# A change to a kernel

A Trainium2 kernel in raw Bass. Each change is traced through the code before it is run; then its result is given, and at the end why.

## The inputs

From the reference program:

~~~python
kernel_name = 'mk_vit_tower_d2_tok_img4096_r4_d197e6'
~~~

The reference program's inputs, by name, type and shape:

~~~text
x: float32 [32, 64, 64, 2]
L0_tok_A_abslog: float32 [64, 64]
L0_tok_A_phase: float32 [64, 64]
L0_attn_Wq: float32 [1024, 1024]
L0_attn_Wk: float32 [1024, 1024]
L0_attn_Wv: float32 [1024, 1024]
L0_attn_Wo: float32 [1024, 1024]
L0_ffn_w_idx: int32 [1024, 1024]
L0_ffn_absmax: float32 [16384]
L0_ffn_bias: float32 [1024]
L1_attn_W_in: float32 [4096, 1024]
L1_attn_conv_w: float32 [2048, 4]
L1_attn_conv_b: float32 [2048]
L1_attn_Wx: float32 [96, 2048]
L1_attn_dt_ln_w: float32 [64]
L1_attn_b_ln_w: float32 [16]
L1_attn_c_ln_w: float32 [16]
L1_attn_Wdt: float32 [2048, 64]
L1_attn_dt_bias: float32 [2048]
L1_attn_A: float32 [2048, 16]
L1_attn_D_param: float32 [2048]
L1_attn_W_out: float32 [1024, 2048]
L1_ffn_W_base: float32 [1024, 1024]
L1_ffn_b_base: float32 [1024]
L1_ffn_W_router: float32 [8, 1024]
L1_ffn_A: float32 [8, 16, 1024]
L1_ffn_B: float32 [8, 1024, 16]
~~~

## The kernel

This version passes the check below. Parts that the changes do not touch are left out, as marked.

~~~python
from contextlib import ExitStack
import numpy as np
import concourse.bass as bass
from concourse import mybir
F32 = mybir.dt.float32
F32R = mybir.dt.float32r
BF16 = mybir.dt.bfloat16
I32 = mybir.dt.int32
ALU = mybir.AluOpType
ACT = mybir.ActivationFunctionType
AXX = mybir.AxisListType.X
P = 128
NSEQ, S, E = 32, 64, 1024
NMODE = 64
KC = E // P
NB = 8
NBLK = NSEQ // NB
T = NB * S
DI = 2048
DC = DI // P
NST, RDT, TAPS = 16, 64, 4
PRM = RDT + 2 * NST
NEXP, RANK = 8, 16
LORA_SCALE = 2.0
PI = float(np.pi)
# ... lines 26 to 29 left out
QKV0, WO0, FFN0, WIN0, GATE0, WOUT0, LA0, LB0, BASE0, NSTRIP = 0, 24, 32, 40, 56, 72, 88, 89, 90, 98
RAW = 2
SPL = 4
AHEAD = 3
G = NST // 2
NQ = NST // 4
XT = T // P
RING = 3
CCOL = {}
def constants():
    cols, at = [], 0
    def put(name, a):
        nonlocal at
        a = np.asarray(a, np.float32).reshape(P, -1)
        CCOL[name] = (at, a.shape[1])
        at += a.shape[1]
        cols.append(a)
# ... lines 47 to 53 left out
    ang = np.tile(np.repeat(ang, 2, axis=0), (2, 1))
# ... lines 55 to 70 left out
    put("t32", np.tile(np.arange(32), (P, 1)))
    put("t32x32", np.tile(32 * np.arange(32), (P, 1)))
# ... lines 73 to 76 left out
    put("tie", np.tile(np.tile(np.arange(NEXP, 0, -1), T // P), (P, 1)))
    return np.concatenate(cols, 1)
CONST_ARRAY = constants()
NCONST = CONST_ARRAY.shape[1]
TURN_HI, TURN_LO = 6.28125, 2 * PI - 6.28125
PI_IN = 3.1415925
LN_EXP = "natural_log_exp_and_others"
ROUND = 12582912.0
TAB_SIN, TAB_A, TAB_E, TAB_STEPS = [8, 16, 24, 32], 47, 49, 75
def bf16_parts(x):
    parts, rest = [], np.float32(x)
    for _ in range(3):
        bits = int(rest.view(np.uint32))
        top = np.uint32((bits + 0x7FFF + ((bits >> 16) & 1)) & 0xFFFF0000).view(np.float32)
        parts.append(float(top))
        rest = np.float32(rest - top)
    assert float(rest) == 0.0
    return parts
def code_parts(code):
    return [(n, p) for n, p in enumerate(bf16_parts(code)) if p != 0.0]
CODES = [(i, c) for i, c in enumerate(NF4) if c != 0.0]
MASKS = 6
HALF = KC * P // 2
def strip_use(i0, jj, n):
    return i0 // n + jj * (4 // n)
class Own:
    def __init__(self, eng, sem, start=0):
        self.eng, self.sem, self.start, self.n = eng, sem, start, 0
    def link(self, ins):
        self.n += 1
        ins.then_inc(self.sem, 1)
        self.eng.wait_ge(self.sem, self.start + self.n)
def tower(nc, ins, out, nblk=NBLK, stop=9):
    with ExitStack() as ctx:
        def sem(name):
            return ctx.enter_context(nc.semaphore(name))
        def sb(name, shape, dt=F32, c=ctx):
            return c.enter_context(nc.sbuf_tensor("sb_" + name, shape, dt))
        h0 = nc.dram_tensor("h_after_tok", [NBLK, P, KC, T], F32, kind="Internal").ap()
        w_ffn = nc.dram_tensor("w_ffn_dequantized", [KC, P, KC * P], F32, kind="Internal").ap()
        gates = nc.dram_tensor("gates", [NBLK, DC, P, T], F32, kind="Internal").ap()
# ... lines 118 to 121 left out
        conv = sb("conv", [P, DC, TAPS + 3])
        bias = sb("bias", [P, KC, 2])
        lnw = sb("lnw", [P, 1])
        def C(name, a=0, n=None):
            c0, w = CCOL[name]
            return cst[:, c0 + a:c0 + (w if n is None else a + n)]
# ... lines 128 to 155 left out
        with ExitStack() as c:
            xc = sb("xc", [P, KC, T], F32, c)
            xh = sb("xh", [P, KC, T], F32R, c)
            xl = sb("xl", [P, KC, T], F32R, c)
            ah = sb("ah", [P, KC, T], F32R, c)
            al = sb("al", [P, KC, T], F32R, c)
            with ExitStack() as c2:
                qc = sb("qc", [P, T], F32, c2)
                qs = sb("qs", [P, T], F32, c2)
                kc = sb("kc", [P, T], F32, c2)
                ks = sb("ks", [P, T], F32, c2)
                vf = sb("vf", [P, T], F32, c2)
                vT = sb("vT", [P, T], F32, c2)
# ... lines 169 to 173 left out
                sq = sb("sq", [P, 2, T], F32, c2)
                tA = sb("tA", [P, T], F32, c2)
                tB = sb("tB", [P, T], F32, c2)
                cv = sb("cv", [P, 2, NB, S], F32, c2)
                rt = sb("rt", [P, 8, 32], F32, c2)
# ... lines 179 to 206 left out
        psg = ctx.enter_context(nc.psum_tensor("psg", [P, 4, 512], F32))
        psx = ctx.enter_context(nc.psum_tensor("psx", [P, 4, 512], F32))
# ... lines 209 to 226 left out
        s_wh, s_wl, s_strip = sem("s_wh"), sem("s_wl"), sem("s_strip")
        s_h = sem("s_h")
        s_out = sem("s_out")
        s_upd = sem("s_upd")
        s_mean, s_xc, s_sq, s_squ = sem("s_mean"), sem("s_xc"), sem("s_sq"), sem("s_squ")
        s_r0, s_xn, s_xh, s_xl = sem("s_r0"), sem("s_xn"), sem("s_xh"), sem("s_xl")
        s_act = sem("s_act")
        s_qk, s_perm, s_rot, s_logit = sem("s_qk"), sem("s_perm"), sem("s_rot"), sem("s_logit")
        s_ein, s_exp, s_prob, s_ptm, s_ptc = sem("s_ein"), sem("s_exp"), sem("s_prob"), sem("s_ptm"), sem("s_ptc")
        s_vT, s_vtm = sem("s_vT"), sem("s_vtm")
        s_v, s_pv, s_ao, s_ah, s_al = sem("s_v"), sem("s_pv"), sem("s_ao"), sem("s_ah"), sem("s_al")
        s_conv, s_u, s_gt = sem("s_conv"), sem("s_u"), sem("s_gt")
# ... lines 239 to 247 left out
        s_part, s_fin = sem("s_part"), sem("s_fin")
        s_fx = sem("s_fx")
        s_settle = sem("s_settle")
        s_own = {n: sem(f"s_own_{n}") for n in ("norm", "soft", "conv", "prm", "sp", "y", "route")}
        s_dm, s_sp, s_sp1, s_sp2, s_dlt = sem("s_dm"), sem("s_sp"), sem("s_sp1"), sem("s_sp2"), sem("s_dlt")
        s_dA, s_w, s_scan, s_p, s_acc, s_y = sem("s_dA"), sem("s_w"), sem("s_scan"), sem("s_p"), sem("s_acc"), sem("s_y")
        s_xsh, s_xsl = sem("s_xsh"), sem("s_xsl")
# ... lines 255 to 261 left out
        CR_STRIP, CR_WL, CR_UPD, CR_CONV, CR_U, CR_GT = 1, 2, 4, 4, 2, 4
        CR_F, CR_MK = 2, 16
        CR_DM, CR_DLT, CR_SCAN, CR_Y = 2, 1, 2, 2
        block = ctx.enter_context(nc.Block())
        LNU = 4 * KC
        def strip_done(b, i):
            return b * NSTRIP + i + 1 + CR_STRIP
        def settle(eng):
            eng.sem_inc(s_settle, 1)
        def loop(eng, n):
            settle(eng)
            return eng.Fori(0, n)
        def filter_tables_act(act):
            for t in range(4):
                act.wait_ge(s_tab, TAB_SIN[t])
                act.activation(tab[:, t, :, :], tab[:, t, :, :], ACT.Sin, bias=0.0).then_inc(s_tabA, 1)
            act.wait_ge(s_tab, TAB_A)
            act.activation(gco[:, 0:2, :], gco[:, 0:2, :], ACT.Sin).then_inc(s_tabA, 1)
            act.wait_ge(s_tab, TAB_E)
            act.activation(etab[:, :, :, :], etab[:, :, :, :], ACT.Exp).then_inc(s_tabA, 1)
            act.activation(gco[:, 2, :], mode[:, 0, :], ACT.Exp).then_inc(s_tabA, 1)
# ... lines 283 to 294 left out
            def load_dq(m, q):
                sp.dma_start(dqi[:, q, :], ins["w_idx"][m, :, q * HALF:(q + 1) * HALF]).then_inc(s_dqi[q], 16)
                sp.dma_start(dqa[:, q, :], ins["absmax"][m, :, q * HALF:(q + 1) * HALF]).then_inc(s_dqi[q], 16)
            def store_dq(m, q):
                sp.wait_ge(s_dq, m * 2 + q + 1)
                sp.dma_start(w_ffn[m, :, q * HALF:(q + 1) * HALF], dqw[:, q, :]).then_inc(s_dqw[q], 16)
# ... lines 301 to 314 left out
            def strips(b, i0, n4, src, s0):
                with loop(sp, n4) as jj:
                    for q in range(4):
                        i = i0 + q
                        sp.wait_ge(s_wl, b * NSTRIP + jj * 4 + (i - RAW) + 1 + CR_WL)
                        sp.dma_start(raw[:, i % RAW, :, :].rearrange("p k c -> p (k c)"), src[jj * 4 + (s0 + q)]
                                     ).then_inc(s_raw[i % RAW], 16)
# ... lines 322 to 374 left out
                    ins_ = pool.tensor_scalar(dg[:, n, part, :], C("ident"), value, None, ALU.mult)
# ... lines 376 to 384 left out
            def split(b, i0, jj=0):
                i = b * NSTRIP + jj * 4 + i0
                pool.wait_ge(s_wh, i + 1)
                pool.tensor_tensor(wl[:, i0 % SPL, :, :], raw[:, i0 % RAW, :, :],
                                   wh[:, i0 % SPL, :, :].bitcast(F32), ALU.subtract).then_inc(s_wl, 1)
            def splits(b, i0, i1):
                for i in range(i0, i1):
                    split(b, i)
            def split_loop(b, i0, n4):
                with loop(pool, n4) as jj:
                    for q in range(4):
                        split(b, i0 + q, jj)
# ... lines 397 to 423 left out
        def _(act):
            A = act.activation
# ... lines 426 to 439 left out
            def split(b, i0, jj=0):
                act.wait_ge(s_raw[i0 % RAW], 16 * (b * (NSTRIP // RAW) + strip_use(i0, jj, RAW) + 1))
                if i0 < 4:
                    act.wait_ge(s_strip, b * NSTRIP + CR_STRIP)
                else:
                    act.wait_ge(s_strip, strip_done(b, jj * 4 + (i0 - SPL)))
                A(wh[:, i0 % SPL, :, :], raw[:, i0 % RAW, :, :], ACT.Copy).then_inc(s_wh, 1)
            def norm(b, L):
                for k in range(KC):
                    act.wait_ge(s_xc, b * LNU + L * KC + k + 1)
                    if k >= 2:
                        act.wait_ge(s_squ, b * LNU + L * KC + k - 1)
                    A(sq[:, k % 2, :], xc[:, k, :], ACT.Square).then_inc(s_sq, 1)
                act.wait_ge(s_squ, b * LNU + L * KC + KC)
                own = Own(act, s_act, b * U_ACT + min(L, 3) + L // 3)
                own.link(A(tA[:, :], psx[:, 1, :], ACT.Ln, bias=C("eps_ln")))
                A(tB[:, :], tA[:, :], ACT.Exp, scale=-0.5).then_inc(s_r0, 1)
                for k in range(KC):
                    act.wait_ge(s_xn, b * LNU + L * KC + k + 1)
                    A(xh[:, k, :], xc[:, k, :], ACT.Copy).then_inc(s_xh, 1)
            U_ACT = 4 + 1
            act.wait_ge(s_h0, 16 * NBLK)
            with act.Fori(0, nblk) as b:
                act.preload_act_table_set(LN_EXP)
                if stop >= 2:
# ... lines 465 to 467 left out
                    for j in range(KC + 1):
# ... lines 469 to 480 left out
                        if j >= 1:
                            act.wait_ge(s_ao, b * KC + j)
                            A(ah[:, j - 1, :], ao[:, :, :].rearrange("p b s -> p (b s)"), ACT.Copy).then_inc(s_ah, 1)
                        if j < KC:
                            split(b, 3 * j + 5)
                            act.wait_ge(s_strip, strip_done(b, 3 * j + 2))
                            A(vT[:, :], psg[:, 2, :], ACT.Copy).then_inc(s_vT, 1)
                            act.wait_ge(s_vtm, b * KC + j + 1)
                            if j >= 1:
                                act.wait_ge(s_pv, b * KC + j)
                            A(vf[:, :], psg[:, 2, :], ACT.Copy).then_inc(s_v, 1)
                    with loop(act, 2) as jj:
                        for q in range(4):
# ... lines 494 to 509 left out
                if stop >= 4:
# ... lines 511 to 519 left out
                    with loop(act, DC // 4) as jj:
                        for q in range(4):
                            m = jj * 4 + q
                            split(b, GATE0 + AHEAD + q, jj)
                            act.wait_ge(s_strip, strip_done(b, m + GATE0))
                            act.wait_ge(s_gst[q % 2], (b * (DC // 2) + jj * 2 + q // 2) * 16 + 16)
                            A(gt[:, q % 2, :], psg[:, q, :], ACT.Silu).then_inc(s_gt, 1)
                            act.wait_ge(s_gt, b * DC + m + 1 + CR_GT)
# ... lines 528 to 558 left out
                    def transposed(m):
                        act.wait_ge(s_tr, b * DC + m + 1)
                        if m >= 2:
                            act.wait_ge(s_ur, b * DC * G + (m - 1) * G)
                        A(duT[:, m % 2, :], psg[:, 3, :], ACT.Copy).then_inc(s_duT, 1)
                    def diagonal(m):
                        act.wait_ge(s_y, b * DC + m - 1 + CR_Y)
                        A(dgD[:, m % 2, :], C("ident"), ACT.Copy, scale=conv[:, m, TAPS + 2:TAPS + 3]).then_inc(s_dgD, 1)
                    def parts(m):
                        act.wait_ge(s_acc, b * DC * NQ + m * NQ + NQ)
                        if m >= 1:
                            act.wait_ge(s_fin, b * DC + m)
                        for r in range(2):
                            ins_ = A(twin[:, r, :], psg[:, r, :], ACT.Copy)
                        ins_.then_inc(s_part, 1)
                    def decay(m, k):
                        act.wait_ge(s_dlt, b * DC + m + 1 + CR_DLT)
                        if m * NQ + k >= RING:
                            act.wait_ge(s_scan, b * DC * G + m * G + 2 * k + 2 - 2 * RING + CR_SCAN)
                        for n in range(4):
                            ins_ = A(dA[:, (m * NQ + k) % RING, :, n, 1:S], dlt[:, m % 2, :].rearrange("p (b s) -> p b s", b=NB)[:, :, 1:S],
                                     ACT.Exp, scale=a_sb[:, m * NST + 4 * k + n:m * NST + 4 * k + n + 1])
                        ins_.then_inc(s_dA, 1)
# ... lines 582 to 622 left out
        def _(pe):
# ... lines 624 to 644 left out
            def strip(b, i0, jj, bank, X, Xl, start=True, stop_=True, k0=0):
                pe.wait_ge(s_wl, b * NSTRIP + jj * 4 + i0 + 1 + CR_WL)
                s_ = i0 % SPL
                n = 0
                for w_, x_ in ((wh, X), (wl, X), (wh, Xl)):
                    for k in range(KC):
                        ins_ = mm(psg[:, bank, :], w_[:, s_, k, :], x_[:, k0 + k, :],
                                  start=start and n == 0, stop=stop_ and n == 3 * KC - 1)
                        n += 1
                return ins_.then_inc(s_strip, 1)
            def normed(b, L):
                return (lambda k: pe.wait_ge(s_xh, b * LNU + L * KC + k + 1),
                        lambda k: pe.wait_ge(s_xl, b * LNU + L * KC + k + 1))
            def strip_pair(b, i0, jj, banks, X, Xl, ready, one_chunk=False):
                for s in range(2):
                    pe.wait_ge(s_wl, b * NSTRIP + jj * 4 + i0 + s + 1 + CR_WL)
                    for k in range(KC):
                        kk = k + (KC * s if one_chunk else 0)
                        if s == 0 or one_chunk:
                            ready[0](kk)
                        for n, w_ in enumerate((wh, wl)):
                            mm(psg[:, banks[s], :], w_[:, (i0 + s) % SPL, k, :], X[:, kk, :],
                               start=(k == 0 and n == 0 and not (one_chunk and s)), stop=False)
                for s in range(2):
                    for k in range(KC):
                        kk = k + (KC * s if one_chunk else 0)
                        if s == 0 or one_chunk:
                            ready[1](kk)
                        ins_ = mm(psg[:, banks[s], :], wh[:, (i0 + s) % SPL, k, :], Xl[:, kk, :],
                                  start=False, stop=(k == KC - 1 and not (one_chunk and not s)))
                    ins_.then_inc(s_strip, 1)
            def norm(b, L):
                if L == 0:
                    pe.wait_ge(s_h, 16 * b + 16)
                    for k in range(KC):
                        ins_ = mm(psx[:, 0, :], C("mean"), h[:, k, :], start=(k == 0), stop=(k == KC - 1))
                else:
                    pe.wait_ge(s_hs, (3 * b + L) * (KC + 1))
                    ins_ = mm(psx[:, 0, :], C("mean"), hs[:, :], start=True, stop=True)
                ins_.then_inc(s_mean, 1)
                for k in range(KC):
                    pe.wait_ge(s_sq, b * LNU + L * KC + k + 1)
                    mm(psx[:, 1, :], C("mean"), sq[:, k % 2, :], start=(k == 0), stop=(k == KC - 1)).then_inc(s_squ, 1)
            def upd(b, n):
                pe.wait_ge(s_upd, b * 40 + n + CR_UPD)
            def out_loop(b, i0, p, X, Xl, ready=None):
                with loop(pe, 2) as jj:
                    for q in range(4):
                        if ready and q < 2:
                            if q == 0:
                                upd(b, 8 * p + jj * 4 + 1 - 3)
                                strip_pair(b, i0, jj, (0, 1), X, Xl, ready)
                            continue
                        upd(b, 8 * p + jj * 4 + q - 3)
                        strip(b, i0 + q, jj, q, X, Xl)
            with pe.Fori(0, nblk) as b:
                if stop >= 2:
                    norm(b, 0)
                    for j in range(KC + 1):
                        if j < KC:
                            if j >= 1:
                                pe.wait_ge(s_qk, b * 16 + 2 * j - 1)
                                strip(b, 3 * j, 0, 0, xh, xl)
                            else:
                                strip_pair(b, 0, 0, (0, 1), xh, xl, normed(b, 0))
                        if j >= 1:
                            pe.wait_ge(s_prob, b * KC + j)
                            for t in range(4):
# ... lines 713 to 731 left out
                        if j < KC:
# ... lines 733 to 754 left out
                            ins_.then_inc(s_vtm, 1)
                    out_loop(b, WO0, 0, ah, al, (lambda k: pe.wait_ge(s_ah, b * KC + k + 1),
                                                 lambda k: pe.wait_ge(s_al, b * KC + k + 1)))
                if stop >= 3:
                    norm(b, 1)
                    out_loop(b, FFN0, 1, xh, xl, normed(b, 1))
                if stop >= 4:
                    norm(b, 2)
                    with loop(pe, DC // 4) as jj:
                        pe.wait_ge(s_conv, b * DC + jj * 4 + 1 - 3 + CR_CONV)
                        strip_pair(b, WIN0, jj, (0, 1), xh, xl, normed(b, 2))
                        for q in (2, 3):
                            pe.wait_ge(s_conv, b * DC + jj * 4 + q - 3 + CR_CONV)
                            strip(b, WIN0 + q, jj, q, xh, xl)
                    with loop(pe, DC // 4) as jj:
                        for q in range(4):
                            pe.wait_ge(s_conv, (b + 1) * DC + CR_CONV)
                            pe.wait_ge(s_gt, b * DC + jj * 4 + q - 3 + CR_GT)
                            strip(b, GATE0 + q, jj, q, xh, xl)
# ... lines 774 to 783 left out
                    def tokens(a, i):
                        return a.rearrange("p (j t e) -> p j t e", j=2, e=2)[:, i // 2, :, i % 2]
# ... lines 786 to 789 left out
                    def delta(m):
                        if m >= 1:
                            pe.wait_ge(s_dlt, b * DC + m + CR_DLT)
                        if m >= 3:
                            pe.wait_ge(s_y, b * DC + m - 2 + CR_Y)
                        pe.wait_ge(s_wdt[m % 2], 16 * (b * (DC // 2) + m // 2 + 1))
                        mm(psg[:, 2, :], wdt[:, m % 2, :], xs[0:RDT, :], start=True, stop=True).then_inc(s_dm, 1)
# ... lines 797 to 803 left out
                    def transposes(m):
                        pe.wait_ge(s_dlt, b * DC + m + 1 + CR_DLT)
                        if m == 0:
                            pe.wait_ge(s_dgB, b + 1)
                        else:
                            pe.wait_ge(s_duT, b * DC + m)
                        for i in range(XT):
                            ins_ = pe.transpose(psg[:, 3, i * P:(i + 1) * P], tokens(du[:, :], i), C("ident"))
                        ins_.then_inc(s_tr, 1)
# ... lines 813 to 839 left out
                    def finals(m, busy):
                        if busy:
                            pe.wait_ge(s_dlt, b * DC + m + 3 + CR_DLT)
                        pe.wait_ge(s_dgD, b * DC + m + 1)
                        mm(psg[:, 2, :], dgD[:, m % 2, :], u[:, m, :], start=True, stop=False)
                        pe.wait_ge(s_part, b * DC + m + 1)
                        for r in range(2):
                            ins_ = mm(psg[64 * r:64 * r + 64, 2, :], C("fold"), twin[:, r, :], start=False, stop=True)
                        ins_.then_inc(s_fin, 1)
                    def sums_due(step):
                        if step >= 0:
                            m, at = step // G, step % G
                            sums(m, at // 2, at % 2)
# ... lines 853 to 884 left out
                if stop >= 5:
                    norm(b, 3)
                    pe.wait_ge(s_wl, b * NSTRIP + LA0 + 1 + CR_WL)
                    for k in range(KC):
                        pe.wait_ge(s_xh, b * LNU + 3 * KC + k + 1)
                        for n, w_ in enumerate((wh, wl)):
                            mm(psg[:, 0, :], w_[:, LA0 % SPL, k, :], xh[:, k, :], start=(k == 0 and n == 0), stop=False)
                    settle(pe)
                    for t in range(T // P):
                        for k in range(KC):
                            ins_ = mm(psx[:, 2, t * NEXP:(t + 1) * NEXP], xc[:, k, t * P:(t + 1) * P], wr[:, k, :],
                                      start=(k == 0), stop=(k == KC - 1))
                    ins_.then_inc(s_rout, 1)
                    for k in range(KC):
                        pe.wait_ge(s_xl, b * LNU + 3 * KC + k + 1)
                        ins_ = mm(psg[:, 0, :], wh[:, LA0 % SPL, k, :], xl[:, k, :], start=False, stop=(k == KC - 1))
                    ins_.then_inc(s_strip, 1)
                    pe.wait_ge(s_w16, b + 1)
                    for t in range(T // P):
                        ins_ = pe.transpose(psx[:, 1, t * P:(t + 1) * P], w16[:, t, :], C("ident"))
                    ins_.then_inc(s_wTm, 1)
# ... lines 906 to 917 left out
        def _(v):
# ... lines 919 to 940 left out
            def reduce_turns(dst, ang, tmp, cols):
                own.link(ts(tmp, ang, 1.0 / (2 * PI), C("phase", cols, 1), ALU.mult, ALU.add))
                own.link(ts(tmp, tmp, ROUND, None, ALU.add))
                own.link(ts(tmp, tmp, ROUND, None, ALU.subtract))
                own.link(stt(dst, tmp, -TURN_HI, ang, ALU.mult, ALU.add))
                own.link(stt(dst, tmp, -TURN_LO, dst, ALU.mult, ALU.add))
                own.link(ts(dst, dst, C("phase_rad", cols, 1), None, ALU.add))
                own.link(ts(dst, dst, PI_IN, -PI_IN, ALU.min, ALU.max))
# ... lines 949 to 1021 left out
                    v.wait_ge(s_dqi[q], jj * 32 + 32)
                    v.wait_ge(s_dqw[q], jj * 16 + 16)
                    tt(dqw[:, q, :], psx[:, q, :], dqa[:, q, :], ALU.mult).then_inc(s_dq, 1)
            def newton(own, var, eps, r0, tmp):
                own.link(stt(tmp, var, eps, r0, ALU.add, ALU.mult))
                own.link(tt(tmp, tmp, r0, ALU.mult))
                own.link(ts(tmp, tmp, -0.5, 1.5, ALU.mult, ALU.add))
                own.link(tt(r0, r0, tmp, ALU.mult))
            def norm(b, L):
                v.wait_ge(s_mean, 4 * b + L + 1)
                for k in range(KC):
                    tt(xc[:, k, :], h[:, k, :], psx[:, 0, :], ALU.subtract).then_inc(s_xc, 1)
                v.wait_ge(s_r0, 4 * b + L + 1)
                newton(Own(v, s_own["norm"], b * 16 + L * 4), psx[:, 1, :], C("eps_ln"), tB[:, :], tA[:, :])
                for k in range(KC):
                    tt(xc[:, k, :], xc[:, k, :], tB[:, :], ALU.mult).then_inc(s_xn, 1)
                for k in range(KC):
                    v.wait_ge(s_xn, b * LNU + L * KC + k + 1)
                    v.wait_ge(s_xh, b * LNU + L * KC + k + 1)
                    tt(xl[:, k, :], xc[:, k, :], xh[:, k, :].bitcast(F32), ALU.subtract).then_inc(s_xl, 1)
            def hk(m):
                return h[:, bass.ds(m, 1), :].rearrange("p o t -> p (o t)")
            def start_sum(b, L):
                settle(v)
                v.memset(hs[:, :], 0.0).then_inc(s_hs, 1)
            def add_to_sum(b, L, m):
                v.wait_ge(s_upd, b * 40 + (L - 1) * 8 + m + 1 + CR_UPD)
                v.wait_ge(s_hs, (3 * b + L - 1) * (KC + 1) + m + 1)
                tt(hs[:, :], hs[:, :], hk(m), ALU.add).then_inc(s_hs, 1)
            def add_loop(b, i0, which, L=None):
                if L is not None:
                    start_sum(b, L)
                with loop(v, 2) as jj:
                    for q in range(4):
                        m = jj * 4 + q
                        v.wait_ge(s_strip, strip_done(b, m + i0))
                        if which is None:
                            tt(hk(m), hk(m), psg[:, q, :], ALU.add).then_inc(s_upd, 1)
                        else:
                            stt(hk(m), psg[:, q, :], bias[:, bass.ds(m, 1), which:which + 1].rearrange("p o t -> p (o t)"),
                                hk(m), ALU.add, ALU.add).then_inc(s_upd, 1)
                        if L is not None:
                            add_to_sum(b, L, m)
            def over_b(name, lo=0, hi=P):
                return C(name)[lo:hi, :].unsqueeze(1).to_broadcast([hi - lo, NB, S])
            with v.Fori(0, nblk) as b:
                if stop >= 2:
                    v.wait_ge(s_h, 16 * b + 16)
                    norm(b, 0)
                    for j in range(KC + 1):
# ... lines 1072 to 1089 left out
                        if j < KC:
                            for t, (xcos, xsin) in enumerate(((qc, qs), (kc, ks))):
                                v.wait_ge(s_strip, strip_done(b, 3 * j + t))
                                if j >= 1:
                                    v.wait_ge(s_perm, b * 16 + 2 * j - 1 + t)
                                src = psg[:, t, :].rearrange("p (b s) -> p b s", b=NB)
                                tt(xcos[:, :].rearrange("p (b s) -> p b s", b=NB), src, over_b("cos"), ALU.mult)
                                tt(xsin[:, :].rearrange("p (b s) -> p b s", b=NB), src, over_b("sin"), ALU.mult
                                   ).then_inc(s_qk, 1)
                        if j >= 1:
                            v.wait_ge(s_pv, b * KC + j)
# ... lines 1101 to 1111 left out
                        if j >= 1:
                            v.wait_ge(s_ah, b * KC + j)
                            v.wait_ge(s_ao, b * KC + j)
                            tt(al[:, j - 1, :], ao[:, :, :].rearrange("p b s -> p (b s)"), ah[:, j - 1, :].bitcast(F32),
                               ALU.subtract).then_inc(s_al, 1)
                    add_loop(b, WO0, None, 1)
                if stop >= 3:
                    v.wait_ge(s_upd, b * 40 + 8 + CR_UPD)
                    norm(b, 1)
                    add_loop(b, FFN0, 0, 2)
                if stop >= 4:
                    v.wait_ge(s_upd, b * 40 + 16 + CR_UPD)
                    norm(b, 2)
                    with loop(v, DC // 4) as jj:
                        for q in range(4):
                            m = jj * 4 + q
                            own = Own(v, s_own["conv"], b * 3 * DC + m * 3)
                            x = psg[:, q, :].rearrange("p (b s) -> p b s", b=NB)
                            y = cv[:, q % 2, :, :]
                            def tap(k):
                                return conv[:, bass.ds(m, 1), k:k + 1].rearrange("p o t -> p (o t)")
                            v.wait_ge(s_strip, strip_done(b, m + WIN0))
                            v.wait_ge(s_u, b * DC + m - 1 + CR_U)
                            own.link(ts(y, x, tap(3), None, ALU.mult))
                            for d in (1, 2, 3):
                                ins_ = stt(y[:, :, d:S], x[:, :, 0:S - d], tap(3 - d), y[:, :, d:S], ALU.mult, ALU.add)
                                if d < 3:
                                    own.link(ins_)
                            ins_.then_inc(s_conv, 1)
                    v.wait_ge(s_prmA, b + 1)
                    own = Own(v, s_own["prm"], b * 4)
                    newton(own, psx[0:PRM, 1, :], C("eps_rms")[0:PRM, :], tB[0:PRM, :], tA[0:PRM, :])
                    stt(xs[0:PRM, :], psx[0:PRM, 0, :], lnw[0:PRM, :], tB[0:PRM, :], ALU.mult, ALU.mult).then_inc(s_xs, 1)
                    v.wait_ge(s_xsh, b + 1)
                    tt(xsl[0:PRM, :], xs[0:PRM, :], xsh[0:PRM, :].bitcast(F32), ALU.subtract).then_inc(s_xsl, 1)
                    v.wait_ge(s_bt, b + 1)
                    for i in range(XT):
# ... lines 1149 to 1159 left out
                    def soft_sum(m):
                        x = psg[:, 2, :]
                        own = Own(v, s_own["sp"], b * 3 * DC + m * 3)
                        v.wait_ge(s_sp1, b * DC + m + 1)
                        own.link(stt(x, spt[:, 1, :], 1.0, x, ALU.subtract, ALU.subtract))
                        own.link(tt(x, dlt[:, m % 2, :], x, ALU.subtract))
                    def drive_sum(m):
                        x = psg[:, 2, :]
                        own = Own(v, s_own["sp"], b * 3 * DC + m * 3 + 2)
                        v.wait_ge(s_sp2, b * DC + m + 1)
                        if m >= 1:
                            v.wait_ge(s_tr, b * DC + m)
                        own.link(tt(dlt[:, m % 2, :], spt[:, 0, :], x, ALU.add))
                        tt(du[:, :], dlt[:, m % 2, :], u[:, m, :], ALU.mult).then_inc(s_dlt, 1)
                    def gated(m):
                        v.wait_ge(s_fin, b * DC + m + 1)
                        v.wait_ge(s_gin[m % 2], 16 * (b * (DC // 2) + m // 2 + 1))
                        tt(u[:, m, :], psg[:, 2, :], gin[:, m % 2, :], ALU.mult).then_inc(s_y, 1)
                    def scan(m, g):
                        k, j = g // 2, g % 2
                        v.wait_ge(s_ur, b * DC * G + m * G + g + 1)
                        if j == 0:
                            v.wait_ge(s_dA, b * DC * NQ + m * NQ + k + 1)
                            if m * NQ + k >= RING:
                                v.wait_ge(s_acc, b * DC * NQ + m * NQ + k + 1 - RING)
                        x = (m * NQ + k) % RING
                        v.tensor_tensor_scan(wst[:, x, 4 * j:4 * j + 4, :, :].rearrange("p b n s -> p (b n s)"),
                                             dA[:, x, 4 * j:4 * j + 4, :, :].rearrange("p b n s -> p (b n s)"),
                                             psx[:, 2 * j:2 * j + 2, :].rearrange("p a t -> p (a t)"), 0.0,
                                             ALU.mult, ALU.add).then_inc(s_scan, 1)
# ... lines 1190 to 1212 left out
                if stop >= 5:
                    v.wait_ge(s_upd, b * 40 + 24 + CR_UPD)
                    norm(b, 3)
                    own = Own(v, s_own["route"], b * 19)
                    def by_e(a):
                        return a.rearrange("p (t e) -> p t e", e=NEXP)
                    def spread(a):
                        return a.unsqueeze(2).to_broadcast([P, T // P, NEXP])
                    lg, o1, o2, l2 = (rt[:, n, :] for n in range(4))
                    m1, m2, ex, pick = rt[:, 4, 0:4], rt[:, 4, 4:8], rt[:, 5, 0:4], rt[:, 5, 4:8]
                    r1, r2 = rt[:, 6, 0:4], rt[:, 6, 4:8]
                    v.wait_ge(s_rout, b + 1)
                    own.link(v.tensor_copy(lg, psx[:, 2, 0:T // P * NEXP]))
                    for x, top, one in ((lg, m1, o1), (l2, m2, o2)):
                        own.link(v.tensor_reduce(top, by_e(x), AXX, ALU.max))
                        own.link(tt(by_e(one), by_e(x), spread(top), ALU.is_equal))
# ... lines 1229 to 1239 left out
                    own.link(tt(by_e(o1), by_e(o1), spread(r1), ALU.mult))
                    own.link(tt(by_e(o2), by_e(o2), spread(r2), ALU.mult))
                    own.link(tt(o1, o1, o2, ALU.add))
                    assert own.n == 19, own.n
                    v.tensor_copy(w16[:, :, :].rearrange("p t (e r) -> p t e r", r=RANK),
                                  by_e(o1).unsqueeze(3).to_broadcast([P, T // P, NEXP, RANK])).then_inc(s_w16, 1)
                    v.wait_ge(s_wT, b + 1)
                    v.wait_ge(s_strip, strip_done(b, LA0))
                    tt(wT[:, :], wT[:, :], psg[:, 0, :], ALU.mult).then_inc(s_hw, 1)
                    v.wait_ge(s_hw, b + 1)
                    v.wait_ge(s_hwh, b + 1)
                    tt(hwl[:, :], wT[:, :], hwh[:, :].bitcast(F32), ALU.subtract).then_inc(s_hwl, 1)
                    for m in range(KC):
                        if m < KC - 1:
# ... lines 1254 to 1260 left out
def strips_of(wT):
    i, o = wT.shape
    a = wT.reshape(i // (KC * P), KC, P, o // P, P).transpose(3, 0, 2, 1, 4)
    return a.reshape(o // P, i // (KC * P), P, KC * P)
# ... lines 1265 to 1273 left out
    conv = np.concatenate([n["L1_attn_conv_w"], n["L1_attn_conv_b"][:, None], n["L1_attn_dt_bias"][:, None],
                           n["L1_attn_D_param"][:, None]], 1)
# ... lines 1276 to 1290 left out
def kernel(**inputs):
# ... lines 1292 to 1295 left out
    for name, a in laid_out(inputs).items():
        a = np.ascontiguousarray(a)
        arrays[f"in_{name}"] = a
        aps[name] = nc.dram_tensor(f"in_{name}", a.shape, mybir.dt.from_np(a.dtype), kind="ExternalInput").ap()
    out = nc.dram_tensor("out_0", (NBLK, P, KC, T), F32, kind="ExternalOutput").ap()
# ... lines 1301 to 1305 left out
~~~

## The check

Each version is built for the chip and then run in the instruction-level simulator with its race detector on. The run must end, and the outputs must be finite and agree with the reference within bounds. A version can fail by a data race, a semaphore race, a deadlock, NaN or inf, wrong values, a read of memory that it has not written, or a refusal by the build. The simulator fills memory that was never written with NaN and refuses most reads of bytes that still belong to an earlier tile.

## Change 1, to the kernel above

~~~diff
--- before.py
+++ after.py
@@ -159,6 +159,9 @@
             xl = sb("xl", [P, KC, T], F32R, c)
             ah = sb("ah", [P, KC, T], F32R, c)
             al = sb("al", [P, KC, T], F32R, c)
+            rstd = sb("rstd", [P, T], F32, c)
+            rcos = sb("rcos", [P, NB, S], F32, c)
+            rsin = sb("rsin", [P, NB, S], F32, c)
             with ExitStack() as c2:
                 qc = sb("qc", [P, T], F32, c2)
                 qs = sb("qs", [P, T], F32, c2)
@@ -229,7 +232,8 @@
         s_out = sem("s_out")
         s_upd = sem("s_upd")
         s_mean, s_xc, s_sq, s_squ = sem("s_mean"), sem("s_xc"), sem("s_sq"), sem("s_squ")
-        s_r0, s_xn, s_xh, s_xl = sem("s_r0"), sem("s_xn"), sem("s_xh"), sem("s_xl")
+        s_r0, s_xh, s_xl = sem("s_r0"), sem("s_xh"), sem("s_xl")
+        s_rstd, s_rT, s_gr = sem("s_rstd"), sem("s_rT"), sem("s_gr")
         s_act = sem("s_act")
         s_qk, s_perm, s_rot, s_logit = sem("s_qk"), sem("s_perm"), sem("s_rot"), sem("s_logit")
         s_ein, s_exp, s_prob, s_ptm, s_ptc = sem("s_ein"), sem("s_exp"), sem("s_prob"), sem("s_ptm"), sem("s_ptc")
@@ -248,7 +252,7 @@
         s_part, s_fin = sem("s_part"), sem("s_fin")
         s_fx = sem("s_fx")
         s_settle = sem("s_settle")
-        s_own = {n: sem(f"s_own_{n}") for n in ("norm", "soft", "conv", "prm", "sp", "y", "route")}
+        s_own = {n: sem(f"s_own_{n}") for n in ("norm", "soft", "conv", "scale", "prm", "sp", "y", "route")}
         s_dm, s_sp, s_sp1, s_sp2, s_dlt = sem("s_dm"), sem("s_sp"), sem("s_sp1"), sem("s_sp2"), sem("s_dlt")
         s_dA, s_w, s_scan, s_p, s_acc, s_y = sem("s_dA"), sem("s_w"), sem("s_scan"), sem("s_p"), sem("s_acc"), sem("s_y")
         s_xsh, s_xsl = sem("s_xsh"), sem("s_xsl")
@@ -264,6 +268,7 @@
         CR_DM, CR_DLT, CR_SCAN, CR_Y = 2, 1, 2, 2
         block = ctx.enter_context(nc.Block())
         LNU = 4 * KC
+        SCALES = 3 + 2 * KC
         def strip_done(b, i):
             return b * NSTRIP + i + 1 + CR_STRIP
         def settle(eng):
@@ -447,6 +452,7 @@
             def norm(b, L):
                 for k in range(KC):
                     act.wait_ge(s_xc, b * LNU + L * KC + k + 1)
+                    A(xh[:, k, :], xc[:, k, :], ACT.Copy).then_inc(s_xh, 1)
                     if k >= 2:
                         act.wait_ge(s_squ, b * LNU + L * KC + k - 1)
                     A(sq[:, k % 2, :], xc[:, k, :], ACT.Square).then_inc(s_sq, 1)
@@ -454,9 +460,6 @@
                 own = Own(act, s_act, b * U_ACT + min(L, 3) + L // 3)
                 own.link(A(tA[:, :], psx[:, 1, :], ACT.Ln, bias=C("eps_ln")))
                 A(tB[:, :], tA[:, :], ACT.Exp, scale=-0.5).then_inc(s_r0, 1)
-                for k in range(KC):
-                    act.wait_ge(s_xn, b * LNU + L * KC + k + 1)
-                    A(xh[:, k, :], xc[:, k, :], ACT.Copy).then_inc(s_xh, 1)
             U_ACT = 4 + 1
             act.wait_ge(s_h0, 16 * NBLK)
             with act.Fori(0, nblk) as b:
@@ -483,8 +486,6 @@
                             A(ah[:, j - 1, :], ao[:, :, :].rearrange("p b s -> p (b s)"), ACT.Copy).then_inc(s_ah, 1)
                         if j < KC:
                             split(b, 3 * j + 5)
-                            act.wait_ge(s_strip, strip_done(b, 3 * j + 2))
-                            A(vT[:, :], psg[:, 2, :], ACT.Copy).then_inc(s_vT, 1)
                             act.wait_ge(s_vtm, b * KC + j + 1)
                             if j >= 1:
                                 act.wait_ge(s_pv, b * KC + j)
@@ -521,7 +522,7 @@
                         for q in range(4):
                             m = jj * 4 + q
                             split(b, GATE0 + AHEAD + q, jj)
-                            act.wait_ge(s_strip, strip_done(b, m + GATE0))
+                            act.wait_ge(s_gr, b * DC + m + 1)
                             act.wait_ge(s_gst[q % 2], (b * (DC // 2) + jj * 2 + q // 2) * 16 + 16)
                             A(gt[:, q % 2, :], psg[:, q, :], ACT.Silu).then_inc(s_gt, 1)
                             act.wait_ge(s_gt, b * DC + m + 1 + CR_GT)
@@ -655,7 +656,10 @@
             def normed(b, L):
                 return (lambda k: pe.wait_ge(s_xh, b * LNU + L * KC + k + 1),
                         lambda k: pe.wait_ge(s_xl, b * LNU + L * KC + k + 1))
-            def strip_pair(b, i0, jj, banks, X, Xl, ready, one_chunk=False):
+            def stat(b, L, k):
+                pe.wait_ge(s_sq, b * LNU + L * KC + k + 1)
+                mm(psx[:, 1, :], C("mean"), sq[:, k % 2, :], start=(k == 0), stop=(k == KC - 1)).then_inc(s_squ, 1)
+            def strip_pair(b, i0, jj, banks, X, Xl, ready, one_chunk=False, L=None):
                 for s in range(2):
                     pe.wait_ge(s_wl, b * NSTRIP + jj * 4 + i0 + s + 1 + CR_WL)
                     for k in range(KC):
@@ -665,6 +669,8 @@
                         for n, w_ in enumerate((wh, wl)):
                             mm(psg[:, banks[s], :], w_[:, (i0 + s) % SPL, k, :], X[:, kk, :],
                                start=(k == 0 and n == 0 and not (one_chunk and s)), stop=False)
+                        if s == 0 and L is not None:
+                            stat(b, L, k)
                 for s in range(2):
                     for k in range(KC):
                         kk = k + (KC * s if one_chunk else 0)
@@ -682,18 +688,15 @@
                     pe.wait_ge(s_hs, (3 * b + L) * (KC + 1))
                     ins_ = mm(psx[:, 0, :], C("mean"), hs[:, :], start=True, stop=True)
                 ins_.then_inc(s_mean, 1)
-                for k in range(KC):
-                    pe.wait_ge(s_sq, b * LNU + L * KC + k + 1)
-                    mm(psx[:, 1, :], C("mean"), sq[:, k % 2, :], start=(k == 0), stop=(k == KC - 1)).then_inc(s_squ, 1)
             def upd(b, n):
                 pe.wait_ge(s_upd, b * 40 + n + CR_UPD)
-            def out_loop(b, i0, p, X, Xl, ready=None):
-                with loop(pe, 2) as jj:
+            def out_loop(b, i0, p, X, Xl, ready=None, L=None):
+                for jj in range(2):
                     for q in range(4):
-                        if ready and q < 2:
+                        if ready and q < 2 and jj == 0:
                             if q == 0:
-                                upd(b, 8 * p + jj * 4 + 1 - 3)
-                                strip_pair(b, i0, jj, (0, 1), X, Xl, ready)
+                                upd(b, 8 * p + 1 - 3)
+                                strip_pair(b, i0, 0, (0, 1), X, Xl, ready, L=L)
                             continue
                         upd(b, 8 * p + jj * 4 + q - 3)
                         strip(b, i0 + q, jj, q, X, Xl)
@@ -706,7 +709,7 @@
                                 pe.wait_ge(s_qk, b * 16 + 2 * j - 1)
                                 strip(b, 3 * j, 0, 0, xh, xl)
                             else:
-                                strip_pair(b, 0, 0, (0, 1), xh, xl, normed(b, 0))
+                                strip_pair(b, 0, 0, (0, 1), xh, xl, normed(b, 0), L=0)
                         if j >= 1:
                             pe.wait_ge(s_prob, b * KC + j)
                             for t in range(4):
@@ -757,15 +760,16 @@
                                                  lambda k: pe.wait_ge(s_al, b * KC + k + 1)))
                 if stop >= 3:
                     norm(b, 1)
-                    out_loop(b, FFN0, 1, xh, xl, normed(b, 1))
+                    out_loop(b, FFN0, 1, xh, xl, normed(b, 1), 1)
                 if stop >= 4:
                     norm(b, 2)
-                    with loop(pe, DC // 4) as jj:
-                        pe.wait_ge(s_conv, b * DC + jj * 4 + 1 - 3 + CR_CONV)
-                        strip_pair(b, WIN0, jj, (0, 1), xh, xl, normed(b, 2))
-                        for q in (2, 3):
-                            pe.wait_ge(s_conv, b * DC + jj * 4 + q - 3 + CR_CONV)
-                            strip(b, WIN0 + q, jj, q, xh, xl)
+                    for m in range(DC):
+                        if m == 0:
+                            pe.wait_ge(s_conv, b * DC + 1 - 3 + CR_CONV)
+                            strip_pair(b, WIN0, 0, (0, 1), xh, xl, normed(b, 2), L=2)
+                        if m >= 2:
+                            pe.wait_ge(s_conv, b * DC + m - 3 + CR_CONV)
+                            strip(b, WIN0 + m, 0, m % 4, xh, xl)
                     with loop(pe, DC // 4) as jj:
                         for q in range(4):
                             pe.wait_ge(s_conv, (b + 1) * DC + CR_CONV)
@@ -889,6 +893,7 @@
                         pe.wait_ge(s_xh, b * LNU + 3 * KC + k + 1)
                         for n, w_ in enumerate((wh, wl)):
                             mm(psg[:, 0, :], w_[:, LA0 % SPL, k, :], xh[:, k, :], start=(k == 0 and n == 0), stop=False)
+                        stat(b, 3, k)
                     settle(pe)
                     for t in range(T // P):
                         for k in range(KC):
@@ -899,6 +904,10 @@
                         pe.wait_ge(s_xl, b * LNU + 3 * KC + k + 1)
                         ins_ = mm(psg[:, 0, :], wh[:, LA0 % SPL, k, :], xl[:, k, :], start=False, stop=(k == KC - 1))
                     ins_.then_inc(s_strip, 1)
+                    pe.wait_ge(s_rstd, b + 1)
+                    for t in range(T // P):
+                        ins_ = mm(psx[:, 3, t:t + 1], rstd[:, t * P:(t + 1) * P], C("ident", 0, 1), start=True, stop=True)
+                    ins_.then_inc(s_rT, 1)
                     pe.wait_ge(s_w16, b + 1)
                     for t in range(T // P):
                         ins_ = pe.transpose(psx[:, 1, t * P:(t + 1) * P], w16[:, t, :], C("ident"))
@@ -1022,23 +1031,33 @@
                     v.wait_ge(s_dqi[q], jj * 32 + 32)
                     v.wait_ge(s_dqw[q], jj * 16 + 16)
                     tt(dqw[:, q, :], psx[:, q, :], dqa[:, q, :], ALU.mult).then_inc(s_dq, 1)
-            def newton(own, var, eps, r0, tmp):
+            def newton(own, var, eps, r0, tmp, r):
                 own.link(stt(tmp, var, eps, r0, ALU.add, ALU.mult))
                 own.link(tt(tmp, tmp, r0, ALU.mult))
                 own.link(ts(tmp, tmp, -0.5, 1.5, ALU.mult, ALU.add))
-                own.link(tt(r0, r0, tmp, ALU.mult))
+                own.link(tt(r, r0, tmp, ALU.mult))
             def norm(b, L):
+                def low(k):
+                    v.wait_ge(s_xh, b * LNU + L * KC + k + 1)
+                    tt(xl[:, k, :], xc[:, k, :], xh[:, k, :].bitcast(F32), ALU.subtract).then_inc(s_xl, 1)
                 v.wait_ge(s_mean, 4 * b + L + 1)
                 for k in range(KC):
                     tt(xc[:, k, :], h[:, k, :], psx[:, 0, :], ALU.subtract).then_inc(s_xc, 1)
+                    if k >= 2:
+                        low(k - 2)
+                low(KC - 2)
+                low(KC - 1)
                 v.wait_ge(s_r0, 4 * b + L + 1)
-                newton(Own(v, s_own["norm"], b * 16 + L * 4), psx[:, 1, :], C("eps_ln"), tB[:, :], tA[:, :])
-                for k in range(KC):
-                    tt(xc[:, k, :], xc[:, k, :], tB[:, :], ALU.mult).then_inc(s_xn, 1)
-                for k in range(KC):
-                    v.wait_ge(s_xn, b * LNU + L * KC + k + 1)
-                    v.wait_ge(s_xh, b * LNU + L * KC + k + 1)
-                    tt(xl[:, k, :], xc[:, k, :], xh[:, k, :].bitcast(F32), ALU.subtract).then_inc(s_xl, 1)
+                newton(Own(v, s_own["norm"], b * 16 + L * 4), psx[:, 1, :], C("eps_ln"), tB[:, :], tA[:, :], rstd[:, :])
+                if L == 0:
+                    r = rstd[:, :].rearrange("p (b s) -> p b s", b=NB)
+                    own = Own(v, s_own["scale"], b * SCALES)
+                    own.link(tt(rcos[:, :, :], over_b("cos"), r, ALU.mult))
+                    own.link(tt(rsin[:, :, :], over_b("sin"), r, ALU.mult))
+                if L == 3:
+                    v.sem_inc(s_rstd, 1)
+            def scaled(b, at, x):
+                Own(v, s_own["scale"], b * SCALES + at).link(tt(x, x, rstd[:, :], ALU.mult))
             def hk(m):
                 return h[:, bass.ds(m, 1), :].rearrange("p o t -> p (o t)")
             def start_sum(b, L):
@@ -1058,6 +1077,7 @@
                         if which is None:
                             tt(hk(m), hk(m), psg[:, q, :], ALU.add).then_inc(s_upd, 1)
                         else:
+                            scaled(b, m + 2 + which * (KC + 1), psg[:, q, :])
                             stt(hk(m), psg[:, q, :], bias[:, bass.ds(m, 1), which:which + 1].rearrange("p o t -> p (o t)"),
                                 hk(m), ALU.add, ALU.add).then_inc(s_upd, 1)
                         if L is not None:
@@ -1093,8 +1113,8 @@
                                 if j >= 1:
                                     v.wait_ge(s_perm, b * 16 + 2 * j - 1 + t)
                                 src = psg[:, t, :].rearrange("p (b s) -> p b s", b=NB)
-                                tt(xcos[:, :].rearrange("p (b s) -> p b s", b=NB), src, over_b("cos"), ALU.mult)
-                                tt(xsin[:, :].rearrange("p (b s) -> p b s", b=NB), src, over_b("sin"), ALU.mult
+                                tt(xcos[:, :].rearrange("p (b s) -> p b s", b=NB), src, rcos[:, :, :], ALU.mult)
+                                tt(xsin[:, :].rearrange("p (b s) -> p b s", b=NB), src, rsin[:, :, :], ALU.mult
                                    ).then_inc(s_qk, 1)
                         if j >= 1:
                             v.wait_ge(s_pv, b * KC + j)
@@ -1114,6 +1134,11 @@
                             v.wait_ge(s_ao, b * KC + j)
                             tt(al[:, j - 1, :], ao[:, :, :].rearrange("p b s -> p (b s)"), ah[:, j - 1, :].bitcast(F32),
                                ALU.subtract).then_inc(s_al, 1)
+                        if j < KC:
+                            v.wait_ge(s_strip, strip_done(b, 3 * j + 2))
+                            if j >= 1:
+                                v.wait_ge(s_vtm, b * KC + j)
+                            tt(vT[:, :], psg[:, 2, :], rstd[:, :], ALU.mult).then_inc(s_vT, 1)
                     add_loop(b, WO0, None, 1)
                 if stop >= 3:
                     v.wait_ge(s_upd, b * 40 + 8 + CR_UPD)
@@ -1125,22 +1150,28 @@
                     with loop(v, DC // 4) as jj:
                         for q in range(4):
                             m = jj * 4 + q
-                            own = Own(v, s_own["conv"], b * 3 * DC + m * 3)
+                            own = Own(v, s_own["conv"], b * 4 * DC + m * 4)
                             x = psg[:, q, :].rearrange("p (b s) -> p b s", b=NB)
                             y = cv[:, q % 2, :, :]
                             def tap(k):
                                 return conv[:, bass.ds(m, 1), k:k + 1].rearrange("p o t -> p (o t)")
                             v.wait_ge(s_strip, strip_done(b, m + WIN0))
                             v.wait_ge(s_u, b * DC + m - 1 + CR_U)
+                            own.link(tt(psg[:, q, :], psg[:, q, :], rstd[:, :], ALU.mult))
                             own.link(ts(y, x, tap(3), None, ALU.mult))
                             for d in (1, 2, 3):
                                 ins_ = stt(y[:, :, d:S], x[:, :, 0:S - d], tap(3 - d), y[:, :, d:S], ALU.mult, ALU.add)
                                 if d < 3:
                                     own.link(ins_)
                             ins_.then_inc(s_conv, 1)
+                    with loop(v, DC // 4) as jj:
+                        for q in range(4):
+                            m = jj * 4 + q
+                            v.wait_ge(s_strip, strip_done(b, m + GATE0))
+                            tt(psg[:, q, :], psg[:, q, :], rstd[:, :], ALU.mult).then_inc(s_gr, 1)
                     v.wait_ge(s_prmA, b + 1)
                     own = Own(v, s_own["prm"], b * 4)
-                    newton(own, psx[0:PRM, 1, :], C("eps_rms")[0:PRM, :], tB[0:PRM, :], tA[0:PRM, :])
+                    newton(own, psx[0:PRM, 1, :], C("eps_rms")[0:PRM, :], tB[0:PRM, :], tA[0:PRM, :], tB[0:PRM, :])
                     stt(xs[0:PRM, :], psx[0:PRM, 0, :], lnw[0:PRM, :], tB[0:PRM, :], ALU.mult, ALU.mult).then_inc(s_xs, 1)
                     v.wait_ge(s_xsh, b + 1)
                     tt(xsl[0:PRM, :], xs[0:PRM, :], xsh[0:PRM, :].bitcast(F32), ALU.subtract).then_inc(s_xsl, 1)
@@ -1213,7 +1244,7 @@
                 if stop >= 5:
                     v.wait_ge(s_upd, b * 40 + 24 + CR_UPD)
                     norm(b, 3)
-                    own = Own(v, s_own["route"], b * 19)
+                    own = Own(v, s_own["route"], b * 20)
                     def by_e(a):
                         return a.rearrange("p (t e) -> p t e", e=NEXP)
                     def spread(a):
@@ -1222,7 +1253,10 @@
                     m1, m2, ex, pick = rt[:, 4, 0:4], rt[:, 4, 4:8], rt[:, 5, 0:4], rt[:, 5, 4:8]
                     r1, r2 = rt[:, 6, 0:4], rt[:, 6, 4:8]
                     v.wait_ge(s_rout, b + 1)
-                    own.link(v.tensor_copy(lg, psx[:, 2, 0:T // P * NEXP]))
+                    v.wait_ge(s_rT, b + 1)
+                    rT = rt[:, 7, 0:T // P]
+                    own.link(v.tensor_copy(rT, psx[:, 3, 0:T // P]))
+                    own.link(tt(by_e(lg), by_e(psx[:, 2, 0:T // P * NEXP]), spread(rT), ALU.mult))
                     for x, top, one in ((lg, m1, o1), (l2, m2, o2)):
                         own.link(v.tensor_reduce(top, by_e(x), AXX, ALU.max))
                         own.link(tt(by_e(one), by_e(x), spread(top), ALU.is_equal))
@@ -1240,11 +1274,12 @@
                     own.link(tt(by_e(o1), by_e(o1), spread(r1), ALU.mult))
                     own.link(tt(by_e(o2), by_e(o2), spread(r2), ALU.mult))
                     own.link(tt(o1, o1, o2, ALU.add))
-                    assert own.n == 19, own.n
+                    assert own.n == 20, own.n
                     v.tensor_copy(w16[:, :, :].rearrange("p t (e r) -> p t e r", r=RANK),
                                   by_e(o1).unsqueeze(3).to_broadcast([P, T // P, NEXP, RANK])).then_inc(s_w16, 1)
                     v.wait_ge(s_wT, b + 1)
                     v.wait_ge(s_strip, strip_done(b, LA0))
+                    scaled(b, 2 + KC, psg[:, 0, :])
                     tt(wT[:, :], wT[:, :], psg[:, 0, :], ALU.mult).then_inc(s_hw, 1)
                     v.wait_ge(s_hw, b + 1)
                     v.wait_ge(s_hwh, b + 1)
~~~

### Trace

1. Hunks in order.
- `rstd`, `rcos`, `rsin`: three 2 KiB-per-partition tensors in scope `c`.
- Semaphores: `s_xn` goes; `s_rstd`, `s_rT`, `s_gr`, `s_own["scale"]` come; `SCALES = 3 + 2 * KC` = 19.
- ACT `norm`: `xh` is copied from unscaled `xc` inside the square loop. ACT loses the `vT` copy and its `s_strip` wait. Its gate wait becomes `s_gr`.
- PE: `stat` moves from `norm` into `strip_pair` (L=0,1,2) and the LA0 loop (L=3). `out_loop` and the WIN loop are unrolled. `rT` matmuls go into psx bank 3.
- Vector: `newton` gets a result operand; `norm` interleaves `low`; `scaled`, `rcos`/`rsin`, the `vT` multiply, a conv pre-scale, a gate loop and router scaling are added; route count goes 19 to 20.

2. Can the interleaved norm deadlock? ACT runs xh0, sq0, xh1, sq1, xh2, then waits `b * LNU + L * KC + k - 1`, which at k=2 is stat 0. PE runs xh0, two matmuls, sq0, stat0, xh1. Vector runs sub0, sub1, sub2, then `low(0)`, which needs xh0. At k=7, ACT needs stat 5, PE needs xh5 and sq5, and both precede it. Each wait points backwards. After k=7 Vector does low 6 and 7 and only then waits `s_r0`, while PE's stats need only xh and sq. No cycle.

3. Does the pair's first wait create one? `pe.wait_ge(s_wl, ... i0 + s + 1 + CR_WL)` now precedes stat 0, and ACT sits in `norm` until the stats come. So strip i0 must be split by ACT before its norm. `split(b, GATE0 + AHEAD + q, jj)` shows ACT running three strips ahead, and inside the QKV loop `split(b, 3 * j + 5)` presupposes three earlier splits. The prelude at lines 465 to 467 and the norm calls for L=1, 2 and 3 are left out, so their order cannot be confirmed for these layers; running ahead favours splits first. This remains a risk.

4. Does the early `xh`/`xl` write overrun old readers? Both follow `s_mean`, directly or through `s_xc`, and PE issues the mean after the previous strips. The Trainium skill's TensorE page says matmuls complete in program order, so old reads of xh, xl and the router's `xc` are over. Vector's `low(k)` read of `xc` is ordered through s_xc, ACT and s_xh.

5. PSUM: stats write psx bank 1 while Vector subtracts from psx bank 0 and PE accumulates in psg 0 and 1. These are distinct banks, and the skill's PSUM page limits both the `first_mm` clear and collisions to one bank and quadrant. Previous bank 1 readers on Vector precede the new `s_xc`, hence `s_sq`. PE can now pass the pair before `newton` reads bank 1; in L=1 it writes only psg until `norm(b, 2)`, which waits `s_hs`. In L=2 the gate strips wait for all convs. In L=3 the transposes into bank 1 wait `s_w16`, after newton. In L=0 the left-out matmul into bank 1 depends on `ks`, which Vector makes after newton.

6. Unrolled loops. `out_loop` jj=0 pair waits 8p-2 as before. At jj=1, q=0 waits 8p+1, so bank 0's first consumer is done; q=1 waits 8p+2. WIN: m=2 waits -1, m=4 waits 1, m=15 waits 12, from m=4 on each freeing bank m%4. Slot `i0 % SPL` = m%4 since WIN0=40. All of `xh` and `xl` was awaited in the pair. `settle` only increments a semaphore that no printed line waits on.

7. Own counts. Scale: two links at L=0 reach 2; FFN m=0..7 start at 2..9, reaching 10; LA starts at 2+KC=10, reaching 11; `which=1` starts at m+11, reaching 19 at m=7. That is SCALES, provided the left-out BASE add uses `which=1` after LA. `s_upd` has 40 per block, five groups of 8, so LB adds apart from BASE and rstd is not applied twice. Conv: links are the scale, ts, d=1, d=2, so 4 per m, matching `b * 4 * DC + m * 4`. Route: one copy added, 20.

8. The `vT` multiply on Vector: it waits `strip_done(b, 3 * j + 2)` and, for j>=1, `s_vtm` at j. PE transposes into psg bank 2 after `s_vT`, as before. It comes after `al` for j-1, which needs `s_ah`; ACT does ah(j-1) and split 3j+5 before its `s_vtm` wait, so no loop shows there. PE's `s_vtm` increment ends iteration j, so its earlier perm work does not need vT. Part of the order (733 to 754, 1101 to 1111) is left out. At j=0 of the next block, later PE strips already prove the old transposes done.

9. Gate: PE strip m, Vector scales psg in place and increments `s_gr`, ACT waits m+1, Silu increments `s_gt`, and PE reuses the bank only after `s_gt` at m-3. Vector reaches this loop after its conv loop, on which PE's gate strips wait, and the needed `s_u` comes earlier on ACT. It closes.

10. Is each new read written first? `rstd` is written by the last newton link, which Vector waits on before every use; `v.sem_inc(s_rstd, 1)` also follows that wait, so PE sees finished data. `rcos` and `rsin` are linked. The `rT` matmul has K=128, M=128, N=1, giving rstd of row 0 per token; the mean matmul leaves all rows equal. Bank 3 is read after `s_rT`. Each router tensor_tensor has at most one PSUM tensor input, and `rt[:, 7, 0:4]` is inside 8 rows. The prm newton keeps `tB` as result.

11. Arithmetic: q and k get rstd through rcos/rsin, v through vT, FFN, WIN, gate, LA and BASE on output, router by rT. Scaling per token commutes with the contraction, and WIN is scaled before the conv shifts tokens. Every norm consumer printed is covered.

12. Scope `c` grows 6 KiB per partition. Lines 118 to 121, 169 to 173 and 179 to 206 hide other tensors, so the total cannot be formed, nor whether a later tensor overlays `rstd`.

13. Nothing printed fails. The riskiest access is the stat inside `strip_pair` behind `s_wl`, supported by ACT splitting AHEAD strips early; a deadlock there is the main alternative, then space. The forecast is a pass.

Verdict before the run: it passes the check (chance of passing: 77 in 100).

### Result

The version passed the check. It also gave the right result on a Trainium2 chip.

## Why change 1 passed

A near version deadlocked:

~~~text
DeadlockException: Deadlock detected!
simulate(): machine quiescent with 8 timeline(s) still parked — deadlock:
  Core 0: DVE waits for an instruction of its own.
  The program has branches, so an instruction said to be still to come may never run.
  Core 0: DVE is stuck at I-12086 (TensorTensor, kernel.py:1283): s_own_scale (Sem187) is 11 and must be >= 19. DVE I-9525 (TensorTensor, kernel.py:1055) adds 1 on each pass of its loop, and DVE is stuck in that loop at I-12086; 10 more instructions would add to it.
  Core 0: ACT is stuck at I-3670 (Activation, kernel.py:620): s_hw (Sem213) is 0 and must be >= 1. DVE I-12086 (TensorTensor, kernel.py:1283) would add 1, but DVE is stuck at it.
[cut]
~~~

From that version to this one:

~~~diff
--- before.py
+++ after.py
@@ -1078,5 +1078,5 @@
                             tt(hk(m), hk(m), psg[:, q, :], ALU.add).then_inc(s_upd, 1)
                         else:
-                            scaled(b, m + 2 + which * KC, psg[:, q, :])
+                            scaled(b, m + 2 + which * (KC + 1), psg[:, q, :])
                             stt(hk(m), psg[:, q, :], bias[:, bass.ds(m, 1), which:which + 1].rearrange("p o t -> p (o t)"),
                                 hk(m), ALU.add, ALU.add).then_inc(s_upd, 1)
@@ -1280,5 +1280,5 @@
                     v.wait_ge(s_wT, b + 1)
                     v.wait_ge(s_strip, strip_done(b, LA0))
-                    scaled(b, 2 + 2 * KC, psg[:, 0, :])
+                    scaled(b, 2 + KC, psg[:, 0, :])
                     tt(wT[:, :], wT[:, :], psg[:, 0, :], ALU.mult).then_inc(s_hw, 1)
                     v.wait_ge(s_hw, b + 1)
~~~

The change most easily breaks at the numbering of `s_own["scale"]`. Each `scaled(b, at, x)` builds a fresh `Own` and, through `link`, has DVE wait for `b * SCALES + at + 1`, so `at` must equal the number of scale increments already made in the block. That rule comes from the code.

In DVE program order the increments are: 2 for `rcos` and `rsin`, 8 in the FFN loop, 1 at the LoRA-A multiply, then the loop with `which` = 1. The passing lines match: FFN `at` = 2..9, `scaled(b, 2 + KC, psg[:, 0, :])` has 10 and waits for 11, and `which * (KC + 1)` gives 11..18, ending at 19 = `SCALES`.

The near version used `2 + 2 * KC` = 18 at the LoRA-A multiply. The message shows exactly this: DVE stuck at I-12086 with `s_own_scale` at 11, needing 19. I-12086 is the one that adds to `s_hw`, the `tt(wT[:, :], ...)` held behind the helper's wait; the helper's own multiply before it had brought the count from 10 to 11, while the eight increments still needed stood behind I-12086 on the same queue. ACT's wait on `s_hw` at I-3670 is downstream.

The order of the `which` = 1 loop after this multiply is partly in left-out lines; the near run's 11 at that point and this pass agree with it.

The trace in hindsight. Step 7 decided it: it recounted FFN 2..9 to 10, LoRA-A 10 to 11, and the last loop 11 to 19, exactly where the near version failed. It rested on a stated condition about the left-out BASE add, which the result settles.

Step 8 rested on left-out lines (733 to 754, 1101 to 1111), step 3 on the unseen ACT prelude and norm calls, step 12 on unseen tensors; the pass settles the deadlock and space doubts for this version. Step 13 named "the stat inside `strip_pair` behind `s_wl`" as the riskiest access; the near fault was in the scale count instead.

To carry over. When a helper waits on an absolute count of its own engine's semaphore, list every increment in that engine's program order and check that each call's offset equals the increments already made, above all where a call stands between two loops.
